# A change to a kernel

A Trainium2 kernel in raw Bass. Each change is traced through the code before it is run; then its result is given, and at the end why.

## The inputs

The reference program's inputs, by name, type and shape:

~~~text
x: float32 [4, 1024, 256]
ctx_768: float32 [4, 64, 192]
L0_xattn_Wq: float32 [256, 256]
L0_xattn_bq: float32 [256]
L0_xattn_Wk: float32 [192, 256]
L0_xattn_bk: float32 [256]
L0_xattn_Wv: float32 [192, 256]
L0_xattn_bv: float32 [256]
L0_ffn_Wg: float32 [8, 256]
L0_ffn_W1: float32 [8, 256, 1024]
L0_ffn_b1: float32 [8, 1024]
L0_ffn_W2: float32 [8, 1024, 256]
L0_ffn_b2: float32 [8, 256]
~~~

## The kernel

This version passes the check below. Parts that the changes do not touch are left out, as marked.

~~~python
from contextlib import ExitStack
import concourse.bass as bass
from concourse import mybir
P = 128
F32 = mybir.dt.float32
F32R = mybir.dt.float32r
BF16 = mybir.dt.bfloat16
I32 = mybir.dt.int32
ALU = mybir.AluOpType
ACT = mybir.ActivationFunctionType
AX = mybir.AxisListType
EPS = 1e-5
ROUNDER = 12582912.0
TOP_K = 2
CAP_RATIO = 1.05
def upto(value):
    return max(value, 0) if isinstance(value, int) else value
def xattn_moe(nc, x, ctx, Wq, bq, Wk, bk, Wv, bv, Wg, W1, b1, W2, b2, out):
    B, S, D = x.shape
    T = B * S
    KEYS, CD = ctx.shape[1:]
    E, _, H = W1.shape
    C = int(round(TOP_K * T * CAP_RATIO / E))
    TILES = T // P
    PAIRS = TILES // 2
    PB = PAIRS // B
    KD = D // P
    HC = H // P
    CR = CD - P
    ST = -(-C // P)
    UT = 3
    UE = ST // UT
    LAST = (C - (ST - 1) * P + 1) // 2 * 2
    SLOTS = ST * P
    MOST = SLOTS + C - 1 - ((ST - 1) * P + LAST)
    UNITS = E * UE
    BODY = 2 * UE
    ROW = D + E
    NT = E * ST
    KG = KEYS + E + 1
    XW = ROW + 1
    XR = 8
    STEPS = PAIRS + 6
    RR = 6
    X1 = 4
    CH = 8
    EARLY = TILES - CH
    assert TILES == 4 * CH
    CHOICES = TOP_K * E
    CHUNKS = TILES // CH
    BIG = 8192
    HALF_ROW = (P - 1) / (2.0 * P)
    assert (ST - 1) * P + LAST <= MOST < SLOTS and CHOICES * TILES == 512 and CHOICES * CH == P and T + P <= BIG
    assert KD == 2 and PB == 4 and ST % UT == 0 and UE == 3 and KEYS == 64 and P < CD <= 2 * P and TILES % 2 == 0
    with ExitStack() as stack:
        def sb(name, shape, dt=F32):
            return stack.enter_context(nc.sbuf_tensor(name, shape, dt))
        def sem(name):
            return stack.enter_context(nc.semaphore(name))
        rows_dram = nc.dram_tensor("rows_scratch", (T + P, ROW), F32).ap()
        bank = [stack.enter_context(nc.psum_tensor(f"bank{i}", [P, 512], F32)) for i in range(8)]
# ... lines 62 to 64 left out
        ident = sb("ident", [P, P])
        zeros = sb("zeros", [P, ROW])
        b1_sb = sb("b1_sb", [E * HC, P])
        b1T = sb("b1T", [P, E * HC])
        slot_token = sb("slot_token", [P, NT], I32)
        unit_token = sb("unit_token", [P, BODY, UT], I32)
        w1_raw = sb("w1_raw", [P, KD, H])
        w2_raw = sb("w2_raw", [P, HC, D])
# ... lines 73 to 78 left out
        def tmp(name, shape, dt=F32):
            return early.enter_context(nc.sbuf_tensor(name, shape, dt))
# ... lines 81 to 88 left out
        before = tmp("before", [P, P], BF16)
        ones_bf = tmp("ones_bf", [P, P], BF16)
        later = tmp("later", [P, CHUNKS * P], BF16)
# ... lines 92 to 143 left out
        same = tmp("same", [P, TILES, E])
# ... lines 145 to 149 left out
        count = tmp("count", [P, CHUNKS, TOP_K, CH])
        slot = tmp("slot", [P, CHUNKS, TOP_K, CH])
        slot_lo = tmp("slot_lo", [P, CHUNKS, TOP_K, CH], BF16)
        tile_of = tmp("tile_of", [P, CHUNKS, TOP_K, CH], BF16)
# ... lines 154 to 185 left out
        xg_copied = sem("xg_copied")
        ssq_made, var1_made, rstd1_made = sem("ssq_made"), sem("var1_made"), sem("rstd1_made")
        score_scaled = sem("score_scaled")
        probs_made, pT_made, pT_copied, att_made = sem("probs_made"), sem("pT_made"), sem("pT_copied"), sem("att_made")
        pinv_made, x1_made, stats2_made, mv2_made = sem("pinv_made"), sem("x1_made"), sem("stats2_made"), sem("mv2_made")
        var2_made, rstd2_made, shift2_made = sem("var2_made"), sem("rstd2_made"), sem("shift2_made")
        rows0_made, rows1_made = sem("rows0_made"), sem("rows1_made")
        x1_stored = [sem(f"x1_stored{i}") for i in range(X1)]
        rows_stored = [sem(f"rows_stored{i}") for i in range(RR // 2)]
        gmax_made, gsub_made, gexp_made, gsum_made, ginv_made, rows_gated = (
            sem("gmax_made"), sem("gsub_made"), sem("gexp_made"), sem("gsum_made"), sem("ginv_made"),
            sem("rows_gated"))
        route = sem("route")
        mean_col_made = sem("mean_col_made")
        same_choice_made = sem("same_choice_made")
        counts_made, counts_copied, place_made = sem("counts_made"), sem("counts_copied"), sem("place_made")
        iota_scaled = sem("iota_scaled")
        token_rows_made = sem("token_rows_made")
        tile_hot_made, hot_made, hot_free = sem("tile_hot_made"), sem("hot_made"), sem("hot_free")
        table_made, slots_ready = sem("table_made"), sem("slots_ready")
        w1_in, w2_in = sem("w1_in"), sem("w2_in")
        b2_in = [sem("b2_in0"), sem("b2_in1")]
        w1_hi_made, w1_lo_made, w2_hi_made, w2_lo_made = sem("w1_hi_made"), sem("w1_lo_made"), sem("w2_hi_made"), sem("w2_lo_made")
        rows_in = [sem(f"rows_in{i}") for i in range(3)]
        first_in = [sem(f"first_in{i}") for i in range(UT)]
        gelu_loaded = sem("gelu_loaded")
        unit_token_made, gate_copied = sem("unit_token_made"), sem("gate_copied")
        turned, in_hi_made, in_lo_made = sem("turned"), sem("in_hi_made"), sem("in_lo_made")
        up_made, gelu_made, h_hi_made, h_lo_made = sem("up_made"), sem("gelu_made"), sem("h_hi_made"), sem("h_lo_made")
        down_made, y_summed, y_ready, y_added = sem("down_made"), sem("y_summed"), sem("y_ready"), sem("y_added")
        x_pairs = x.rearrange("b s d -> (b s) d").rearrange("(n t p) d -> n p t d", t=2, p=P)
        out_pairs = out[0:T, :].rearrange("(n t p) d -> n p t d", t=2, p=P)
        rows_batches = rows_dram[0:T, :].rearrange("(n t p) d -> n p t d", t=4, p=P)
        w1_view = W1.rearrange("e (k p) h -> e p k h", p=P)
        w2_view = W2.rearrange("e (c p) d -> e p c d", p=P)
        def one(view, i):
            if isinstance(i, int):
                return view[i]
            names = "abc"[:len(view.shape) - 1]
            return view[bass.ds(i, 1)].rearrange(f"o {' '.join(names)} -> (o {names[0]}) {' '.join(names[1:])}")
        def cols(ap, start, size):
            return ap[:, start:start + size] if isinstance(start, int) else ap[:, bass.ds(start, size)]
        def due(s, lag):
            return 0 <= s - lag < PAIRS
        def batch_due(s, lag):
            batch, rest = divmod(s - lag - 5, 2)
            return batch if rest == 0 and 1 <= batch <= TILES // 4 else None
        def routing_due(s, lag):
            chunk, rest = divmod(s - 10 - lag, CH // 2)
            return chunk if rest == 0 and 0 <= chunk < CHUNKS - 1 else None
        def stored(p):
            return rows_stored[p % RR // 2], 16 * (p // RR + 1)
        def steps_of_part3(eng, step):
            with eng.Fori(0, UNITS // BODY - 1) as it:
                for u in range(BODY):
                    step(it, u, False)
            for u in range(BODY):
                step(UNITS // BODY - 1, u, True)
        def tile_rows(u, j):
            return LAST if u % UE == UE - 1 and j == UT - 1 else P
        def token_rows(u, j):
            return C - (ST - 1) * P if u % UE == UE - 1 and j == UT - 1 else P
        def unit_cols(u):
            return (UT - 1) * P + tile_rows(u, UT - 1)
        assert B == 4
        routed = []
        block = stack.enter_context(nc.Block())
        @block.sync
        def _(sp):
            def load_x(pair, ring):
                sp.dma_start(x_sb[:, ring, :, 0:D], x_pairs[pair]).then_inc(x_in[ring], 16)
            sp.dma_start(ctx_sb[:, :, 0:CD], ctx.rearrange("b k c -> (b k) c").rearrange("(n p) c -> p n c", p=P)).then_inc(ctx_in, 16)
            sp.dma_start(wk_sb[:, 0, 0:D], Wk[0:P, :]).then_inc(wk_in, 16)
            sp.dma_start(wk_sb[0:CR, 1, 0:D], Wk[P:CD, :]).then_inc(wk_in, 16)
            sp.dma_start(wg_sb[:], Wg).then_inc(wg_in, 16)
            sp.dma_start(b1_sb[:], b1.rearrange("e (c p) -> (e c) p", p=P)).then_inc(b1_in, 16)
            sp.dma_start(wv_sb[:, 0, 0:D], Wv[0:P, :]).then_inc(wv_in, 16)
            sp.dma_start(wv_sb[0:CR, 1, 0:D], Wv[P:CD, :]).then_inc(wv_in, 16)
            sp.dma_start(bv_sb[:, 0:D], bv.rearrange("(o d) -> o d", o=1).to_broadcast([P, D])).then_inc(wv_in, 16)
            sp.wait_ge(zeroed, 1)
            for i, done in enumerate(x1_stored + rows_stored):
                part = slice(P * i // 7, P * (i + 1) // 7)
                sp.dma_start(rows_dram[T + part.start:T + part.stop, :], zeros[part, :]).then_inc(done, 16)
            def load_w1(e):
                sp.dma_start(w1_raw[:], one(w1_view, e)).then_inc(w1_in, 16)
            def load_w2(e):
                sp.dma_start(w2_raw[:], one(w2_view, e)).then_inc(w2_in, 16)
            def load_b2(e, ring):
                sp.dma_start(b2_wide[:, ring], (b2[e:e + 1] if isinstance(e, int) else b2[bass.ds(e, 1)]).to_broadcast([P, D])).then_inc(b2_in[ring], 16)
            def store_rows(batch):
                sp.wait_ge(rows_gated, batch)
                first = 2 * (batch - 1) % RR
                sp.dma_start(rows_batches[batch - 1], rows[:, first:first + 2].rearrange("p n t d -> p (n t) d")).then_inc(rows_stored[first // 2], 16)
            for pair in range(1, XR):
                load_x(pair, pair)
            load_w1(0)
            load_w2(0)
            load_b2(0, 0)
            for pair in range(PAIRS):
                sp.wait_ge(x1_made, pair + 1)
                if pair + XR < PAIRS:
                    load_x(pair + XR, pair % XR)
                sp.dma_start(out_pairs[pair], x1[:, pair % X1, :, 0:D]).then_inc(x1_stored[pair % X1], 16)
                if batch_due(pair + 4, 1) is not None:
                    store_rows(batch_due(pair + 4, 1))
            for batch in (TILES // 4 - 1, TILES // 4):
                store_rows(batch)
            def step3(it, u, last):
                e = 2 * it + u // UE
                if last and u >= UE:
                    return
                if u % UE == 0:
                    sp.wait_ge(w1_hi_made, 4 * e + 4)
                    sp.wait_ge(w1_lo_made, 4 * e + 4)
                    load_w1(e + 1)
                    sp.wait_ge(w2_hi_made, 4 * e + 4)
                    sp.wait_ge(w2_lo_made, 4 * e + 4)
                    load_w2(e + 1)
                    sp.wait_ge(y_summed, UT * UE * e + UT)
                    load_b2(e + 1, (u // UE + 1) % 2)
            sp.wait_ge(rows_in[1], 16 * UT)
            steps_of_part3(sp, step3)
            sp.wait_ge(y_added, 16 * (UT * UNITS + UT))
        @block.gpsimd
        def _(pool):
            n = 0
            def const(ins):
                nonlocal n
                n += 1
                ins.then_inc(consts, 1)
            small = dict(allow_small_or_imprecise_dtypes=True)
            pool.sem_inc(rows0_made, 1)
            pool.wait_ge(zeroed, 2)
            const(pool.affine_select(out=ident[:], in_=ones[:], compare_op=ALU.is_equal, fill=0.0, base=0, pattern=[[-1, P]], channel_multiplier=1))
            const(pool.memset(minus_half[:], -0.5))
            for start, stop in ((0, 48), (48, 96), (96, P)):
                pool.dma_start(out[T + start:T + stop, :], zeros[start:stop, 0:D]).then_inc(y_added, 16)
            pool.memset(a_sb[:, :, :, KG - 1:KG], -float(D) ** -1.5).then_inc(mean_col_made, 1)
            pool.memset(v_sb[:], 0.0).then_inc(values_zeroed, 1)
            const(pool.memset(gathered[:], 0.0))
            pool.wait_ge(consts, n)
            def routing_constants(part):
                if part == 0:
                    pool.iota(expert_no[:, 0], [[0, TILES], [ST, E]], base=-NT, channel_multiplier=0, **small).then_inc(filled, 1)
                    pool.iota(expert_no[:, 1], [[0, TILES], [-ST, E]], base=NT + 1, channel_multiplier=0, **small).then_inc(filled, 1)
                    pool.iota(row0[:], [[0, 1]], base=0, channel_multiplier=1, **small).then_inc(routing_consts, 1)
                if part == 1:
                    pool.wait_ge(filled, 2)
                    pool.tensor_scalar(first_slot[:, 0], expert_no[:, 0], 1.0, -HALF_ROW, ALU.mult, ALU.add).then_inc(routing_consts, 1)
                    pool.tensor_scalar(first_slot[:, 1], expert_no[:, 1], 1.0, HALF_ROW - (C - 1.0) / P, ALU.mult, ALU.add).then_inc(routing_consts, 1)
                if part == 2:
                    pool.iota(iota_odd[:], [[2, P], [0, CH]], base=1 - P, channel_multiplier=0, **small).then_inc(routing_consts, 1)
                    pool.iota(trash[:], [[0, 1]], base=T - BIG, channel_multiplier=1, **small).then_inc(routing_consts, 1)
                if part == 3:
                    pool.iota(iota_tile[:, 0], [[1, NT], [0, CH]], base=-NT, channel_multiplier=0, **small).then_inc(routing_consts, 1)
                    pool.iota(iota_tile[:, 1], [[-1, NT], [0, CH]], base=NT + 1, channel_multiplier=0, **small).then_inc(routing_consts, 1)
                if part == 4:
                    pool.iota(tile_no[:, 0], [[1, TILES]], base=-3 * BIG // P, channel_multiplier=0, **small).then_inc(routing_consts, 1)
                    pool.iota(tile_no[:, 1], [[1, TILES]], base=-2 * BIG // P, channel_multiplier=0, **small).then_inc(routing_consts, 1)
                    pool.memset(ones_bf[:], 1.0).then_inc(routing_consts, 1)
                    pool.memset(before[:], 1.0 / P).then_inc(filled, 1)
                if part == 5:
                    pool.wait_ge(filled, 3)
                    pool.affine_select(out=before[:], in_=before[:], compare_op=ALU.is_gt, fill=0.0, base=0, pattern=[[1, P]], channel_multiplier=-1).then_inc(routing_consts, 1)
                if part in (6, 7):
                    k = part - 6
# ... lines 352 to 384 left out
            def unit_tokens(it, u):
                unit, index = BODY * it + u, u % BODY
                pool.tensor_copy(unit_token[:, index], cols(slot_token, UT * unit, UT)).then_inc(unit_token_made, 1)
            def gather(it, u, j):
                ring, index, n_rows = u % 3, u % BODY, tile_rows(u, j)
                if j == 0:
                    pool.wait_ge(unit_token_made, BODY * it + u + 1)
                    pool.sem_inc(pool_waits, 1)
                pool.indirect_dma_start(
                    gathered[0:n_rows, ring, j, :], None, rows_dram[:, :],
                    bass.IndirectOffsetOnAxis(ap=unit_token[0:n_rows, index, j:j + 1], axis=0),
                ).then_inc(rows_in[ring], 16)
            for p in range(PAIRS - RR, PAIRS, 2):
                pool.wait_ge(rows_stored[p % RR // 2], 16 * (p // RR + 2))
            for ring in range(X1):
                pool.wait_ge(x1_stored[ring], 16 * (PAIRS // X1 + 1))
            pool.wait_ge(slots_ready, 1)
            for u in range(3):
                for j in range(UT):
                    n_rows = tile_rows(u, j)
                    pool.indirect_dma_start(
                        gathered[0:n_rows, u, j, :], None, rows_dram[:, :],
                        bass.IndirectOffsetOnAxis(ap=slot_token[0:n_rows, UT * u + j:UT * u + j + 1], axis=0),
                    ).then_inc(rows_in[u] if u else first_in[j], 16)
            for u in range(3):
                unit_tokens(0, u)
            def step3(it, u, last):
                unit = BODY * it + u
                more = not last or u + 3 < BODY
                if more:
                    pool.wait_ge(turned, unit + 1)
                    pool.wait_ge(gate_copied, unit + 1)
                    unit_tokens(it, u + 3)
                for j in range(UT):
                    if more:
                        gather(it, u + 3, j)
                    n_rows, tile = token_rows(u, j), UT * unit + j
                    pool.wait_ge(y_ready, tile + UT + 1)
                    pool.wait_ge(y_added, 16 * (tile + UT))
                    pool.sem_inc(pool_waits, 1)
                    pool.indirect_dma_start(
                        out[:, :], bass.IndirectOffsetOnAxis(ap=unit_token[0:n_rows, u, j:j + 1], axis=0),
                        y_out[0:n_rows, j, :], None, compute_op=ALU.add,
                    ).then_inc(y_added, 16)
            steps_of_part3(pool, step3)
        @block.scalar
        def _(act):
            act.sem_inc(rows1_made, 1)
            act.dma_start(wq_sb[:], Wq.rearrange("(k p) h -> p k h", p=P)).then_inc(wq_in, 16)
            with nc.allow_non_contiguous_dma(reason="two columns of 128 biases"):
                act.dma_start(bk_sb[:], bk.rearrange("(k p) -> p k", p=P)).then_inc(bk_in, 16)
                act.dma_start(x_sb[:, 0, :, 0:D], x_pairs[0]).then_inc(x_in[0], 16)
                act.dma_start(bq_sb[:], bq.rearrange("(k p) -> p k", p=P)).then_inc(bq_in, 16)
                act.dma_start(bv_col[:], bv.rearrange("(k p) -> p k", p=P)).then_inc(bv_in, 16)
            act.wait_ge(zeroed, 2)
            act.wait_ge(bq_in, 16)
            for k in range(KD):
                act.activation(bq_wide[:, k], ones[:], ACT.Copy, scale=bq_sb[:, k:k + 1]).then_inc(bq_wide_made, 1)
            act.wait_ge(bv_in, 16)
            for k in range(KD):
                act.activation(bv_wide[:, k], ones[:], ACT.Copy, scale=bv_col[:, k:k + 1]).then_inc(bv_wide_made, 1)
            def w1_high(e, par, b):
                w1h, raw = (a[:].rearrange("p k (b h) -> p (k b) h", b=2) for a in (w1_hi[par], w1_raw))
                act.copy(w1h[:, b], raw[:, b]).then_inc(w1_hi_made, 1)
            def w2_high(e, par, b):
                w2h, raw = (a[:].rearrange("p (b c) d -> p b (c d)", b=4) for a in (w2_hi[par], w2_raw))
                act.copy(w2h[:, b], raw[:, b]).then_inc(w2_hi_made, 1)
            def token_rows(chunk, k):
                act.wait_ge(tile_hot_made, 2 * chunk + k + 1)
                if chunk > 1:
                    act.wait_ge(hot_free, 2 * (chunk - 2) + k + 1)
                act.activation(tokens_hot[:, chunk % 2, k, 0], tile_hot[:, chunk % 2, k], ACT.Copy, scale=row0[:]).then_inc(token_rows_made, 1)
            def copy_counts(chunk):
                act.wait_ge(counts_made, chunk + 1)
                act.copy(tile_counts[:, P * chunk:P * (chunk + 1)], ps_count).then_inc(counts_copied, 1)
            def gate_exp(batch):
                act.wait_ge(gsub_made, batch)
                cut = slice(4 * (batch - 1), 4 * batch)
                act.activation(gexp[:, cut], gsub[:, cut], ACT.Exp).then_inc(gexp_made, 1)
            def step1(s):
# ... lines 465 to 479 left out
                if due(s, 1):
# ... lines 481 to 484 left out
                    for t in range(2):
                        ins = act.activation(squares[:, p % 2, t], x_sb[:, p % XR, t, 0:D], ACT.Square, scale=float(D) ** -0.5, bias=x_sb[:, p % XR, t, ROW:XW], accum_out=ssq[:, p % 2, t:t + 1])
                    ins.then_inc(ssq_made, 1)
                if due(s, 2):
# ... lines 489 to 497 left out
                if due(s, 5):
                    p = s - 5
                    act.wait_ge(shift2_made, p + 1)
                    act.wait_ge(*stored(p))
                    act.activation(rows[:, p % RR, 1], x1[:, p % X1, 1], ACT.Identity, scale=rstd2[:, p % 2, 1:2], bias=shift2[:, p % 2, 1:2]).then_inc(rows1_made, 1)
                if 4 <= s < 4 + TOP_K:
                    act.wait_ge(routing_consts, 4)
                    act.activation(iota_slot[:, s - 4], iota_odd[:], ACT.Copy, scale=(0.5 / P, -0.5 / P)[s - 4]).then_inc(iota_scaled, 1)
                if batch_due(s, 0) is not None:
                    gate_exp(batch_due(s, 0))
                if routing_due(s, 1) is not None:
                    copy_counts(routing_due(s, 1))
                for k in range(TOP_K):
                    if routing_due(s, 3 + k) is not None:
                        token_rows(routing_due(s, 3 + k), k)
                if 8 <= s < 16:
# ... lines 514 to 518 left out
            for s in range(STEPS):
                step1(s)
            token_rows(CHUNKS - 2, 1)
            copy_counts(CHUNKS - 1)
            for k in range(TOP_K):
                token_rows(CHUNKS - 1, k)
            act.wait_ge(small_copied, 3)
            act.activation(trash_gelu[:], b1T[:, 0:1], ACT.Gelu).then_inc(gelu_loaded, 1)
            def input_high(it, u):
                unit, N = BODY * it + u, unit_cols(u)
                for k in range(KD):
                    act.wait_ge(turned, unit + 1)
                    act.wait_ge(up_made, upto(HC * (unit - 1) + 1))
                    act.copy(in_hi[u % 2][:, k, 0:N], ps_turn[k][:, 0:N]).then_inc(in_hi_made, 1)
            def gelu(it, u, c):
                unit, N = BODY * it + u, unit_cols(u)
                e, chunk = 2 * it + u // UE, HC * u + c
                n = HC * unit + c
                act.wait_ge(up_made, n + 2)
                act.wait_ge(h_lo_made, upto(n - 2))
                act.sem_inc(act_waits, 1)
                act.activation(h_f32[:, chunk % 3, 0:N], ps_up[chunk % 3][:, 0:N], ACT.Gelu, bias=cols(b1T, HC * e + c, 1)).then_inc(gelu_made, 1)
            input_high(0, 0)
            for c in range(HC):
                if c == HC // 2:
                    input_high(0, 1)
                gelu(0, 0, c)
            def scale(it, u, j):
                unit, m = BODY * it + u, tile_rows(u, j)
                act.wait_ge(y_added, 16 * (UT * unit + j + 1))
                act.wait_ge(y_summed, UT * (unit + 1) + j + 1)
                act.sem_inc(act_waits, 1)
                act.activation(y_out[0:m, j], y_sum[0:m, j], ACT.Copy, scale=gate_of[0:m, u % 3, j:j + 1]).then_inc(y_ready, 1)
            def step3(it, u, last):
                unit = BODY * it + u
                e, par = 2 * it + u // UE, (u // UE + 1) % 2
                for c in range(HC):
                    if not last or u + 1 < BODY:
                        gelu(it, u + 1, c)
                    if c % 2 == 1 and (not last or u < UE):
                        if u % UE == 0:
                            act.wait_ge(w1_in, 16 * (e + 2))
                            act.wait_ge(up_made, HC * unit + 1)
                            w1_high(e + 1, par, c // 2)
                        if u % UE == 1:
                            act.wait_ge(w2_in, 16 * (e + 2))
                            act.wait_ge(down_made, upto(UT * (unit - 1) + 1))
                            w2_high(e + 1, par, c // 2)
                    if c == 4:
                        scale(it, u, 0)
                    if c == 5 and (not last or u + 2 < BODY):
                        input_high(it, u + 2)
                    if c == 7:
                        scale(it, u, 1)
                scale(it, u, 2)
            steps_of_part3(act, step3)
        @block.vector
        def _(dve):
            for begun in (y_summed, y_ready):
                dve.sem_inc(begun, UT)
            dve.memset(zeros[:], 0.0).then_inc(zeroed, 1)
            dve.memset(ones[:], 1.0).then_inc(zeroed, 1)
            dve.memset(ctx_sb[:, :, CD:2 * P], 0.0).then_inc(padded, 1)
            dve.memset(wk_sb[CR:P, 1, :], 0.0).then_inc(padded, 1)
            dve.memset(wv_sb[CR:P, 1, :], 0.0).then_inc(padded, 1)
            dve.memset(zeros_bf[:], 0.0).then_inc(zeroed, 1)
# ... lines 585 to 613 left out
            def key_biases():
                dve.wait_ge(prep_pe, 8)
                dve.tensor_copy(c_sb[:], bank[7][:, 0:B * KEYS]).then_inc(c_copied, 1)
            def value_weights():
                dve.wait_ge(prep_pe, 9)
                dve.tensor_copy(wvT[:], bank[3][:].rearrange("p (k i) -> p k i", k=KD)).then_inc(wvT_copied, 1)
            def value_gates():
                dve.wait_ge(prep_pe, 10)
                dve.wait_ge(wv_in, 48)
                dve.tensor_copy(wv_sb[:, :, D:ROW], bank[4][:, 0:2 * E].rearrange("p (n e) -> p n e", n=2)).then_inc(vg_copied, 1)
                dve.tensor_copy(bv_sb[:, D:ROW], bank[4][:, 2 * E:3 * E]).then_inc(vg_copied, 1)
            def values(two):
                dve.wait_ge(prep_pe, 11 + two)
                dve.wait_ge(vg_copied, 2)
                dve.wait_ge(values_zeroed, 1)
                for b in (2 * two, 2 * two + 1):
                    made = slice(b % 2 * KEYS, (b % 2 + 1) * KEYS)
                    for t in range(2):
                        dve.tensor_tensor(v_sb[t * KEYS:(t + 1) * KEYS, b, t], bank[5 + 2 * two][made, 0:ROW], bv_sb[made], ALU.add).then_inc(values_made, 1)
            n = 0
            def then(ins, meanwhile=lambda: None):
                nonlocal n
                n += 1
                ins.then_inc(route, 1)
                meanwhile()
                dve.wait_ge(route, n)
            def by_chunk(ap, c0, c1):
                return ap[:, CH * c0:CH * c1].rearrange("p (c t) e -> p c t e", t=CH)
            def by_row(ap, c0, c1):
                return ap[:, CH * c0:CH * c1].rearrange("p (c t) e -> p c (t e)", t=CH)
            def wide(ap):
                return ap.rearrange("p c (t o) -> p c t o", o=1).to_broadcast([*ap.shape, E])
            def choose_first(c0, c1, meanwhile=lambda: None):
                first, starts = choice[:, c0:c1, 0], by_chunk(first_slot[:, 0], c0, c1)
                then(dve.scalar_tensor_tensor(out=by_row(same, c0, c1), in0=by_row(gsub, c0, c1), scalar=0.0, in1=by_row(first_slot[:, 0], c0, c1), op0=ALU.is_equal, op1=ALU.mult))
                then(dve.tensor_reduce(first, by_chunk(same, c0, c1), AX.X, ALU.min))
                then(dve.tensor_tensor(hot[:, c0:c1, 0], starts, wide(first), ALU.is_equal), meanwhile)
                then(dve.scalar_tensor_tensor(out=by_row(rest, c0, c1), in0=hot[:, c0:c1, 0].rearrange("p c t e -> p c (t e)"), scalar=-2.0, in1=by_row(gexp, c0, c1), op0=ALU.mult, op1=ALU.add))
            def choose_second(c0, c1, meanwhile=lambda: None):
                some, left, most = by_chunk(same, c0, c1), by_chunk(rest, c0, c1), best[:, c0:c1]
                second, starts = choice[:, c0:c1, 1], by_chunk(first_slot[:, 1], c0, c1)
                then(dve.tensor_reduce(most, left, AX.X, ALU.max))
                then(dve.tensor_tensor(some, left, wide(most), ALU.is_equal), meanwhile)
                then(dve.tensor_tensor(some, some, starts, ALU.mult))
                then(dve.tensor_reduce(second, some, AX.X, ALU.max))
                then(dve.tensor_tensor(hot[:, c0:c1, 1], starts, wide(second), ALU.is_equal))
            def slots(c0, c1, meanwhile=lambda: None):
                def flat(ap):
                    return ap[:, c0:c1].rearrange("p c k t -> p (c k t)")
                dve.wait_ge(place_made, c1)
                then(dve.tensor_tensor(picked[:, c0:c1].rearrange("p c k t e -> p (c k t e)"), ps_place[:, P * c0:P * c1], hot[:, c0:c1].rearrange("p c k t e -> p (c k t e)"), ALU.mult), meanwhile)
                then(dve.tensor_reduce(count[:, c0:c1].rearrange("p c k t -> p (c k) t"), picked[:, c0:c1].rearrange("p c k t e -> p (c k) t e"), AX.X, ALU.add))
                then(dve.scalar_tensor_tensor(out=flat(slot), in0=flat(count), scalar=float(MOST) / P, in1=flat(choice), op0=ALU.min, op1=ALU.add))
                then(dve.tensor_scalar(flat(tile_of), flat(slot), ROUNDER, -ROUNDER, ALU.add, ALU.add))
                then(dve.tensor_tensor(flat(slot_lo), flat(slot), flat(tile_of), ALU.subtract))
            def of_chunk(row, chunk, size):
                return over(row[:, CH * chunk:CH * (chunk + 1)], size)
            def over(row, size):
                return row.rearrange("p (o n) -> p o n", o=1).to_broadcast([P, size, CH])
            def tile_ones(chunk, k):
                if chunk > 1:
                    dve.wait_ge(hot_free, 2 * (chunk - 2) + k + 1)
                dve.tensor_tensor(tile_hot[:, chunk % 2, k], iota_tile[:, k], over(tile_of[:, chunk, k], NT), ALU.is_equal).then_inc(tile_hot_made, 1)
            def slot_ones(chunk, k):
                dve.tensor_tensor(slot_hot[:, chunk % 2, k], iota_slot[:, k], over(slot_lo[:, chunk, k], P), ALU.is_equal)
            def tile_numbers(chunk, k):
                dve.wait_ge(tile_hot_made, 2 * chunk + k + 1)
                dve.tensor_tensor(tokens_hot[:, chunk % 2, k, 1], tile_hot[:, chunk % 2, k], of_chunk(tile_no[:, k], chunk, NT), ALU.mult).then_inc(hot_made, 1)
            def one_hots(chunk, k):
                tile_ones(chunk, k)
                slot_ones(chunk, k)
                tile_numbers(chunk, k)
            def gate_max(batch, logits):
                r = batch % 2
                dve.tensor_reduce(gmax[:, r], logits, AX.X, ALU.max).then_inc(gmax_made, 1)
            def gate_sub(batch, logits):
                r, cut = batch % 2, slice(4 * (batch - 1), 4 * batch)
                dve.wait_ge(gmax_made, batch)
                dve.tensor_tensor(gsub[:, cut], logits, gmax[:, r].rearrange("p (t o) -> p t o", o=1).to_broadcast([P, 4, E]), ALU.subtract).then_inc(gsub_made, 1)
            def gate_sum(batch):
                dve.wait_ge(gexp_made, batch)
                dve.tensor_reduce(gsum[:, batch % 2], gexp[:, 4 * (batch - 1):4 * batch], AX.X, ALU.add).then_inc(gsum_made, 1)
            def gate_inverse(batch):
                dve.wait_ge(gsum_made, batch)
                dve.reciprocal(ginv[:, batch % 2], gsum[:, batch % 2]).then_inc(ginv_made, 1)
            def gate_rows(batch):
                first = 2 * (batch - 1) % RR
                dve.wait_ge(ginv_made, batch)
                inv = ginv[:, batch % 2].rearrange("p (t o) -> p t o", o=1).to_broadcast([P, 4, E])
                dve.tensor_tensor(rows[:, first:first + 2, :, D:ROW].rearrange("p n t e -> p (n t) e"), gexp[:, 4 * (batch - 1):4 * batch], inv, ALU.mult).then_inc(rows_gated, 1)
            def gate_logits(batch):
                first = 2 * (batch - 1) % RR
                return rows[:, first:first + 2, :, D:ROW].rearrange("p n t e -> p (n t) e")
            def step1(s):
                if due(s, 4):
# ... lines 709 to 747 left out
                batch, gated = batch_due(s, 0), batch_due(s, 1)
                if batch is not None:
                    dve.wait_ge(rows0_made, 2 * batch + 1)
                    dve.wait_ge(rows1_made, 2 * batch + 1)
                    gate_max(batch, gate_logits(batch))
                if gated is not None:
                    gate_sum(gated)
                if due(s, 4):
# ... lines 756 to 761 left out
                    ins.then_inc(mv2_made, 1)
                if batch is not None:
                    gate_sub(batch, gate_logits(batch))
                if gated is not None:
                    gate_inverse(gated)
                if s == 0:
# ... lines 768 to 771 left out
                if s in (2, 4):
                    values(s // 2 - 1)
                if routing_due(s, 0) is not None:
                    chunk = routing_due(s, 0)
                    if chunk == 0:
# ... lines 777 to 781 left out
                    routed.append(n)
                if gated is not None:
                    gate_rows(gated)
                if routing_due(s, 2) is not None:
                    chunk = routing_due(s, 2)
                    slots(chunk, chunk + 1)
                    one_hots(chunk, 0)
                if routing_due(s, 3) is not None:
                    one_hots(routing_due(s, 3), 1)
            for s in range(STEPS):
                step1(s)
            last, chunk = TILES // 4, CHUNKS - 1
            dve.wait_ge(gexp_made, last)
            choose_first(chunk, CHUNKS)
            choose_second(chunk, CHUNKS)
            routed.append(n)
            gate_sum(last)
            gate_inverse(last)
            gate_rows(last)
            slots(chunk, CHUNKS)
            for k in range(TOP_K):
                one_hots(chunk, k)
            def w1_low(e, par, b):
                w1h, w1l, raw = (a[:].rearrange("p k (b h) -> p (k b) h", b=2) for a in (w1_hi[par], w1_lo[par], w1_raw))
                dve.wait_ge(w1_hi_made, 4 * e + b + 1)
                dve.tensor_tensor(w1l[:, b], raw[:, b], w1h[:, b].bitcast(F32), ALU.subtract).then_inc(w1_lo_made, 1)
            def w2_low(e, par, b):
                w2h, w2l, raw = (a[:].rearrange("p (b c) d -> p b (c d)", b=4) for a in (w2_hi[par], w2_lo[par], w2_raw))
                dve.wait_ge(w2_hi_made, 4 * e + b + 1)
                dve.tensor_tensor(w2l[:, b], raw[:, b], w2h[:, b].bitcast(F32), ALU.subtract).then_inc(w2_lo_made, 1)
# ... lines 812 to 820 left out
            def input_low(it, u):
                unit, N, ring = BODY * it + u, unit_cols(u), u % 3
                e = 2 * it + u // UE
                for k in range(KD):
                    dve.wait_ge(in_hi_made, KD * unit + k + 1)
                    dve.tensor_tensor(in_lo[u % 2][:, k, 0:N], ps_turn[k][:, 0:N], in_hi[u % 2][:, k, 0:N].bitcast(F32), ALU.subtract).then_inc(in_lo_made, 1)
                gate = gathered[:, ring, :, D + e:D + e + 1] if isinstance(e, int) else gathered[:, ring, :, bass.ds(D + e, 1)]
                dve.wait_ge(y_ready, upto(UT * (unit - 2) + 1))
                dve.tensor_copy(gate_of[:, ring], gate.rearrange("p j o -> p (j o)")).then_inc(gate_copied, 1)
            def hidden_high(it, u, c):
                unit, N, chunk = BODY * it + u, unit_cols(u), HC * u + c
                dve.wait_ge(gelu_made, HC * unit + c + 1)
                dve.tensor_copy(h_hi[u % 2][:, c, 0:N], h_f32[:, chunk % 3, 0:N]).then_inc(h_hi_made, 1)
            def hidden_low(it, u, c):
                unit, N, chunk = BODY * it + u, unit_cols(u), HC * u + c
                dve.wait_ge(h_hi_made, HC * unit + c + 1)
                dve.tensor_tensor(h_lo[u % 2][:, c, 0:N], h_f32[:, chunk % 3, 0:N], h_hi[u % 2][:, c, 0:N].bitcast(F32), ALU.subtract).then_inc(h_lo_made, 1)
            def add_bias(it, u, j):
                unit, par, m = BODY * it + u, (u // UE) % 2, tile_rows(u, j)
                tile = UT * unit + j
                if u % UE == 0 and j == 0:
                    dve.wait_ge(b2_in[par], 16 * (it + 1))
                dve.wait_ge(down_made, tile + 2)
                dve.wait_ge(y_ready, tile + 1)
                dve.tensor_tensor(y_sum[0:m, j], ps_y[j][0:m, 0:D], b2_wide[0:m, par], ALU.add).then_inc(y_summed, 1)
            input_low(0, 0)
            for c in range(HC):
                if c == HC // 2:
                    input_low(0, 1)
                hidden_high(0, 0, c)
                if c:
                    hidden_low(0, 0, c - 1)
            hidden_low(0, 0, HC - 1)
            def step3(it, u, last):
                unit, e, par = BODY * it + u, 2 * it + u // UE, (u // UE + 1) % 2
                more = not last or u + 1 < BODY
                if more:
                    dve.wait_ge(down_made, upto(UT * unit + 1))
                for c in range(HC):
                    if more:
                        hidden_high(it, u + 1, c)
                        if c:
                            hidden_low(it, u + 1, c - 1)
                    if c % 2 == 1 and (not last or u < UE):
                        if u % UE == 0:
                            w1_low(e + 1, par, c // 2)
                        if u % UE == 1:
                            w2_low(e + 1, par, c // 2)
                    if c == 3:
                        add_bias(it, u, 0)
                    if c == 6:
                        add_bias(it, u, 1)
                        if not last or u + 2 < BODY:
                            input_low(it, u + 2)
                if more:
                    hidden_low(it, u + 1, HC - 1)
                add_bias(it, u, 2)
            steps_of_part3(dve, step3)
        @block.tensor
        def _(pe):
            for begun in (up_made, down_made):
                pe.sem_inc(begun, 1)
            pe.wait_ge(ctx_in, 16)
            pe.wait_ge(consts, 1)
            pe.wait_ge(padded, 3)
            for c in range(2):
                for n in range(2):
                    ins = pe.transpose(bank[0][:, c * B * KEYS + n * P:c * B * KEYS + (n + 1) * P], ctx_sb[:, n, c * P:(c + 1) * P], ident[:])
            ins.then_inc(prep_pe, 1)
            pe.wait_ge(wq_in, 16)
            for i in range(KD):
                for h in range(KD):
                    ins = pe.transpose(bank[1][:, h * D + i * P:h * D + (i + 1) * P], wq_sb[:, i, h * P:(h + 1) * P], ident[:])
            ins.then_inc(prep_pe, 1)
            pe.wait_ge(wk_in, 32)
            pe.wait_ge(ctxT_copied, 1)
            for h in range(KD):
                for c in range(2):
                    ins = pe.matmul(bank[2 + h][:, 0:B * KEYS], wk_sb[:, c, h * P:(h + 1) * P], ctxT[:, c, :], start=(c == 0), stop=(c == 1))
                ins.then_inc(prep_pe, 1)
            pe.wait_ge(b1_in, 16)
            pe.wait_ge(wg_centred, 3)
            pe.transpose(bank[0][:, 0:E * HC], b1_sb[:], ident[0:E * HC, 0:E * HC])
            for k in range(KD):
                ins = pe.transpose(bank[0][:, E * HC + k * E:E * HC + (k + 1) * E], wg_mid[:, k * P:(k + 1) * P], ident[0:E, 0:E])
            ins.then_inc(prep_pe, 1)
# ... lines 907 to 912 left out
            def key_biases():
                pe.wait_ge(bq_wide_made, KD)
                for h in range(KD):
                    ins = pe.matmul(bank[7][:, 0:B * KEYS], bq_wide[:, h, :], keyT[:, h, :], start=(h == 0), stop=(h == KD - 1))
                ins.then_inc(prep_pe, 1)
            def value_weights():
                pe.wait_ge(wv_in, 48)
                for h in range(KD):
                    for c in range(2):
                        ins = pe.transpose(bank[3][:, (2 * h + c) * P:(2 * h + c + 1) * P], wv_sb[:, c, h * P:(h + 1) * P], ident[:])
                ins.then_inc(prep_pe, 1)
            def value_gates():
                pe.wait_ge(wvT_copied, 1)
                pe.wait_ge(bv_wide_made, KD)
                for c in range(2):
                    for h in range(KD):
                        pe.matmul(bank[4][:, c * E:(c + 1) * E], wvT[:, h, c * P:(c + 1) * P], wgT[:, h, :], start=(h == 0), stop=(h == KD - 1))
                for h in range(KD):
                    ins = pe.matmul(bank[4][:, 2 * E:3 * E], bv_wide[:, h, :], wgT[:, h, :], start=(h == 0), stop=(h == KD - 1))
                ins.then_inc(prep_pe, 1)
            def values(two):
                if two == 0:
                    pe.wait_ge(vg_copied, 2)
                    pe.wait_ge(c_copied, 1)
                    pe.wait_ge(a_copied, KD)
                for c in range(2):
                    ins = pe.matmul(bank[5 + 2 * two][:, 0:ROW], ctxT[:, c, two * P:(two + 1) * P], wv_sb[:, c, :], start=(c == 0), stop=(c == 1))
                ins.then_inc(prep_pe, 1)
            def keep_warm(n):
                for _ in range(n):
                    pe.matmul(ps_zeros, zeros_bf[:, 0:P], zeros_bf[:, 0:2 * P], start=True, stop=True)
            def step1(s):
# ... lines 945 to 958 left out
                if due(s, 3):
                    p = s - 3
                    pe.wait_ge(probs_made, p + 1)
                    pe.wait_ge(pT_copied, p)
                    if routing_due(s, 2) is not None:
                        pe.wait_ge(counts_copied, routing_due(s, 2) + 1)
                    pe.transpose(ps_pT, prob[:, p % 2].rearrange("p t k -> p (t k)"), ident[:]).then_inc(pT_made, 1)
# ... lines 966 to 988 left out
                if s == 6:
                    pe.wait_ge(values_made, 2 * B)
                    pe.matmul(ps_place[:], zeros_bf[:, 0:P], zeros_bf[:], start=True, stop=False, skip_group_check=True)
                    pe.matmul(ps_table[:, 0:4 * NT], zeros_bf[:, 0:P], zeros_bf[:, 0:4 * NT], start=True, stop=False, skip_group_check=True)
                if routing_due(s, 2) is not None:
                    place_chunk(routing_due(s, 2))
                for k in range(TOP_K):
                    if routing_due(s, 4 + k) is not None:
                        add_to_table(routing_due(s, 4 + k), k)
                if 4 <= s < PAIRS:
                    keep_warm(7)
                if routing_due(s, 1) is not None:
                    count_chunk(routing_due(s, 1))
            def rank_in_tile(c0, c1):
                pe.matmul(ps_place[:, P * c0:P * c1], before[:], hot[:, c0:c1].rearrange("p c k t e -> p (c k t e)"), start=False, stop=False, skip_group_check=True)
            def count_tiles(chunk):
                return pe.matmul(ps_count, hot[:, chunk].rearrange("p k t e -> p (k t e)"), ones_bf[:], start=True, stop=True)
            def add_earlier(chunk):
                return pe.matmul(ps_place[:, P * chunk:], tile_counts[:, P * chunk:P * (chunk + 1)], later[:, 0:P * (CHUNKS - chunk)], start=False, stop=False, skip_group_check=True)
            def add_to_table(chunk, k):
                tokens = tokens_hot[:, chunk % 2, k].rearrange("p a c n -> p n (a c)")
                pe.wait_ge(hot_made, 2 * chunk + k + 1)
                pe.wait_ge(token_rows_made, 2 * chunk + k + 1)
                for n in range(CH):
                    ins = pe.matmul(ps_table[:, 2 * k * NT:2 * (k + 1) * NT], slot_hot[:, chunk % 2, k, :, n], tokens[:, n], start=False, stop=False, skip_group_check=True)
                ins.then_inc(hot_free, 1)
            def count_chunk(chunk):
                pe.wait_ge(route, routed[chunk])
                pe.wait_ge(counts_copied, chunk)
                count_tiles(chunk).then_inc(counts_made, 1)
                rank_in_tile(chunk, chunk + 1)
            def place_chunk(chunk):
                pe.wait_ge(counts_copied, chunk + 1)
                add_earlier(chunk).then_inc(place_made, 1)
# ... lines 1023 to 1032 left out
            def turn(it, u):
                unit, ring = BODY * it + u, u % 3
                pe.wait_ge(rows_in[ring], 16 * UT * (2 * it + u // 3 + (ring > 0)))
                pe.wait_ge(in_lo_made, KD * unit)
                for k in range(KD):
                    for j in range(UT):
                        m = tile_rows(u, j)
                        ins = pe.transpose(ps_turn[k][:, j * P:j * P + m], gathered[0:m, ring, j, k * P:(k + 1) * P], ident[0:m, 0:m])
                ins.then_inc(turned, 1)
            def up(it, u, c):
                unit, N, e, par = BODY * it + u, unit_cols(u), 2 * it + u // UE, (u // UE) % 2
                if u % UE == 0 and c == 0:
                    pe.wait_ge(w1_hi_made, 4 * e + 4)
                    pe.wait_ge(w1_lo_made, 4 * e + 4)
                chunk, cut = HC * u + c, slice(c * P, (c + 1) * P)
                to = ps_up[chunk % 3][:, 0:N]
                pe.wait_ge(gelu_made, upto(HC * unit + c - 2))
                for k in range(KD):
                    hi, lo = in_hi[u % 2][:, k, 0:N], in_lo[u % 2][:, k, 0:N]
                    if c == 0:
                        pe.wait_ge(in_hi_made, KD * unit + k + 1)
                    pe.matmul(to, w1_hi[par][:, k, cut], hi, start=(k == 0), stop=False)
                    pe.matmul(to, w1_lo[par][:, k, cut], hi, start=False, stop=False)
                    if c == 0:
                        pe.wait_ge(in_lo_made, KD * unit + k + 1)
                    ins = pe.matmul(to, w1_hi[par][:, k, cut], lo, start=False, stop=(k == KD - 1))
                ins.then_inc(up_made, 1)
            def down(it, u, part):
                unit, e, par = BODY * it + u, 2 * it + u // UE, (u // UE) % 2
                if u % UE == 0 and part == 0:
                    pe.wait_ge(w2_hi_made, 4 * e + 4)
                    pe.wait_ge(w2_lo_made, 4 * e + 4)
                for q in range(UT * part, UT * (part + 1)):
                    j, c = q // HC, q % HC
                    m = tile_rows(u, j)
                    to = ps_y[j][0:m, 0:D]
                    if c == 0:
                        pe.wait_ge(y_summed, UT * unit + j + 1)
                    if j == 0:
                        pe.wait_ge(h_lo_made, HC * unit + c + 1)
                    hi, lo = (h[u % 2][:, c, j * P:j * P + m] for h in (h_hi, h_lo))
                    pe.matmul(to, hi, w2_hi[par][:, c, :], start=(c == 0), stop=False)
                    pe.matmul(to, hi, w2_lo[par][:, c, :], start=False, stop=False)
                    ins = pe.matmul(to, lo, w2_hi[par][:, c, :], start=False, stop=(c == HC - 1))
                    if c == HC - 1:
                        ins.then_inc(down_made, 1)
            keep_warm(48)
            for j in range(UT):
                pe.wait_ge(first_in[j], 16)
                for k in range(KD):
                    ins = pe.transpose(ps_turn[k][:, j * P:(j + 1) * P], gathered[:, 0, j, k * P:(k + 1) * P], ident[:])
                if j < UT - 1:
                    keep_warm(5)
            ins.then_inc(turned, 1)
            keep_warm(5)
            for c in range(HC):
                if c == HC // 2:
                    turn(0, 1)
                up(0, 0, c)
            def step3(it, u, last):
                for c in range(HC):
                    if not last or u + 1 < BODY:
                        up(it, u + 1, c)
                    if c == HC // 2 and (not last or u + 2 < BODY):
                        turn(it, u + 2)
                    down(it, u, c)
            steps_of_part3(pe, step3)
_INS = ["x", "ctx_768", "L0_xattn_Wq", "L0_xattn_bq", "L0_xattn_Wk", "L0_xattn_bk", "L0_xattn_Wv", "L0_xattn_bv",
        "L0_ffn_Wg", "L0_ffn_W1", "L0_ffn_b1", "L0_ffn_W2", "L0_ffn_b2"]
def kernel(**inputs):
    import numpy as _np
    import concourse.bacc as _bacc
    from concourse import mybir as _mybir
    from concourse.bass_utils import run_bass_kernel_spmd as _run
    nc = _bacc.Bacc("TRN2", target_bir_lowering=False, num_devices=1)
    arrays, args = {}, []
    for name in _INS:
        a = _np.ascontiguousarray(inputs[name])
        arrays[f"in_{name}_dram"] = a
        args.append(nc.dram_tensor(f"in_{name}_dram", a.shape, _mybir.dt.from_np(a.dtype), kind="ExternalInput").ap())
    B, S, D = inputs["x"].shape
    args.append(nc.dram_tensor("out_0_dram", (B * S + P, D), _mybir.dt.float32, kind="ExternalOutput").ap())
    xattn_moe(nc, *args)
    r = _run(nc, [arrays], core_ids=[0])
    return r.results[0]["out_0_dram"][:B * S].reshape(B, S, D)
~~~

## The check

Each version is built for the chip and then run in the instruction-level simulator with its race detector on. The run must end, and the outputs must be finite and agree with the reference within bounds. A version can fail by a data race, a semaphore race, a deadlock, NaN or inf, wrong values, a read of memory that it has not written, or a refusal by the build. The simulator fills memory that was never written with NaN and refuses most reads of bytes that still belong to an earlier tile. The race detector takes semaphore waits and drains, with what follows from them, as order. Queue order serves between TensorE's matmuls and transposes, except in the row-tile case below; on another engine it does not order a compute instruction's write after an earlier compute instruction's read, whatever the distance. It also counts as data races, when nothing orders them, two engines on one PSUM bank and 32-partition quadrant, reads included; two matmuls from different row tiles of one tiling mode into one bank and quadrant; and two Pool instructions in which different Q7 cores both read or both write the same 16 partitions, the cores being counted from each operand's start partition. A wait on an engine's compute instruction covers its earlier compute instructions. Most reads of SBUF or PSUM bytes last written under another tensor's name are refused, padding included.

## Change 1, to the kernel above

~~~diff
--- before.py
+++ after.py
@@ -212,7 +212,8 @@
         unit_token_made, gate_copied = sem("unit_token_made"), sem("gate_copied")
         turned, in_hi_made, in_lo_made = sem("turned"), sem("in_hi_made"), sem("in_lo_made")
         up_made, gelu_made, h_hi_made, h_lo_made = sem("up_made"), sem("gelu_made"), sem("h_hi_made"), sem("h_lo_made")
-        down_made, y_summed, y_ready, y_added = sem("down_made"), sem("y_summed"), sem("y_ready"), sem("y_added")
+        down_made, y_summed, y_ready = sem("down_made"), sem("y_summed"), sem("y_ready")
+        y_added = [sem(f"y_added{j}") for j in range(UT)]
         x_pairs = x.rearrange("b s d -> (b s) d").rearrange("(n t p) d -> n p t d", t=2, p=P)
         out_pairs = out[0:T, :].rearrange("(n t p) d -> n p t d", t=2, p=P)
         rows_batches = rows_dram[0:T, :].rearrange("(n t p) d -> n p t d", t=4, p=P)
@@ -305,7 +306,8 @@
                     load_b2(e + 1, (u // UE + 1) % 2)
             sp.wait_ge(rows_in[1], 16 * UT)
             steps_of_part3(sp, step3)
-            sp.wait_ge(y_added, 16 * (UT * UNITS + UT))
+            for j in range(UT):
+                sp.wait_ge(y_added[j], 16 * (UNITS + 1))
         @block.gpsimd
         def _(pool):
             n = 0
@@ -318,8 +320,8 @@
             pool.wait_ge(zeroed, 2)
             const(pool.affine_select(out=ident[:], in_=ones[:], compare_op=ALU.is_equal, fill=0.0, base=0, pattern=[[-1, P]], channel_multiplier=1))
             const(pool.memset(minus_half[:], -0.5))
-            for start, stop in ((0, 48), (48, 96), (96, P)):
-                pool.dma_start(out[T + start:T + stop, :], zeros[start:stop, 0:D]).then_inc(y_added, 16)
+            for j, (start, stop) in enumerate(((0, 48), (48, 96), (96, P))):
+                pool.dma_start(out[T + start:T + stop, :], zeros[start:stop, 0:D]).then_inc(y_added[j], 16)
             pool.memset(a_sb[:, :, :, KG - 1:KG], -float(D) ** -1.5).then_inc(mean_col_made, 1)
             pool.memset(v_sb[:], 0.0).then_inc(values_zeroed, 1)
             const(pool.memset(gathered[:], 0.0))
@@ -420,12 +422,14 @@
                         gather(it, u + 3, j)
                     n_rows, tile = token_rows(u, j), UT * unit + j
                     pool.wait_ge(y_ready, tile + UT + 1)
-                    pool.wait_ge(y_added, 16 * (tile + UT))
+                    if u % UE == 0 and j == 0:
+                        for slot in range(UT):
+                            pool.wait_ge(y_added[slot], 16 * (unit + 1))
                     pool.sem_inc(pool_waits, 1)
                     pool.indirect_dma_start(
                         out[:, :], bass.IndirectOffsetOnAxis(ap=unit_token[0:n_rows, u, j:j + 1], axis=0),
                         y_out[0:n_rows, j, :], None, compute_op=ALU.add,
-                    ).then_inc(y_added, 16)
+                    ).then_inc(y_added[j], 16)
             steps_of_part3(pool, step3)
         @block.scalar
         def _(act):
@@ -545,7 +549,7 @@
                 gelu(0, 0, c)
             def scale(it, u, j):
                 unit, m = BODY * it + u, tile_rows(u, j)
-                act.wait_ge(y_added, 16 * (UT * unit + j + 1))
+                act.wait_ge(y_added[j], 16 * (unit + 1))
                 act.wait_ge(y_summed, UT * (unit + 1) + j + 1)
                 act.sem_inc(act_waits, 1)
                 act.activation(y_out[0:m, j], y_sum[0:m, j], ACT.Copy, scale=gate_of[0:m, u % 3, j:j + 1]).then_inc(y_ready, 1)
~~~

### Trace

1. Hunks in order.
 - Semaphores: `y_added` becomes a list of UT = 3 semaphores.
 - sync: the single tail wait becomes three waits of `16 * (UNITS + 1)`.
 - gpsimd prologue: the three zero-row DMAs into `out[T + start:T + stop]` each increment their own `y_added[j]`.
 - gpsimd `step3`: the wait `y_added, 16 * (tile + UT)` before every scatter goes. In its place stand waits on all three semaphores, only where `u % UE == 0 and j == 0`. The scatter increments `y_added[j]`.
 - scalar `scale`: it waits `y_added[j], 16 * (unit + 1)`.
 No buffer, shape or bank changes.

2. Sizes. `TILES == 4 * CH` gives 32 tiles and T = 4096. `CHOICES * TILES == 512` gives CHOICES = 16 and E = 8. C = round(2 * 4096 * 1.05 / 8) = 1075, ST = 9, UE = 3, UNITS = 24, BODY = 6. LAST = 52, and the last tile scatters C - 1024 = 51 rows. There are 72 scatter-adds, nine per expert.

3. Names. The new loop variable `slot` inside gpsimd's `step3` is local to that function. The SBUF tensor `slot` is used by the vector engine's `slots`, another closure, so nothing is clobbered. Every printed use of `y_added` is now indexed, and there are two more semaphores.

4. Counts and deadlock. Each zero DMA gives `y_added[j]` = 16. At unit 0, j = 0 the waits are for 16 on all three, met by the prologue. `scale(0, 0, 0)` waits for 16, also met. Unit 1: `scale` for j waits for 32, which is the zero DMA plus scatter (0, j). Scatter (0, j) needs `y_ready` >= j + 4, that is, the three begun by the vector engine plus j + 1 scales of unit 0. Unit 3: Pool waits for 64, the prologue plus units 0 to 2, all issued earlier on Pool. At the end 16 * 25 = 400 is 1 + 24 increments of 16. No wait asks for an increment that depends on itself.

5. Can different increments meet one wait? The Trainium skill's DMA page warns that two DMAs in flight on one semaphore can satisfy a wait early. Scatter (unit, j) is issued after `y_ready` reached `tile + UT + 1`, so after `scale(unit, j)`. That scale waited `y_added[j]` for `16 * (unit + 1)`, so scatter (unit - 1, j) had landed. At most one DMA is in flight per semaphore. The split closes that question.

6. Does removing the per-scatter wait expose `y_out`? `scale(unit, j)` overwrites `y_out[:, j]` and waits `act.wait_ge(y_added[j], 16 * (unit + 1))`, so the previous reader of that slot has finished. Closed.

7. Does it expose `unit_token`? In step u, Pool rewrites `unit_token[:, (u + 3) % BODY]`, last used by the scatters of unit - 3. Before that, the scatter at (unit - 1, j = 2) waited for `y_ready`, which follows `scale(unit - 1, 0..2)`, and these waited for all scatters of unit - 2. By the same chain unit - 3 is complete. The gathers that read the index there were awaited through `rows_in` by the PE and then `turned`. Closed.

8. Across experts, a token may be in two experts and its `out` row is accumulated twice. At units 0, 3, 6, ... Pool waits for all three semaphores at `16 * (unit + 1)`, so every scatter of the previous expert has landed. The x1 stores and zero rows were awaited too. Closed.

9. Within one expert: which scatters are ordered now? Take the expert of units 0 to 2, tiles 0 to 8. Before, tile 1 waited for 16 * 4, which included tile 0's scatter. Now tile 1 waits only for `y_ready` >= 5. That follows `scale(0, 0, 1)`, which needs `y_added[1]` >= 16 (the zero DMA) and `y_summed`. Nothing there waits on scatter 0. Tile 3 follows tile 0 through `y_added[0]`, but tiles t and t + 1 (and t + 2) have no order. Pool queue order does not help: the Trainium skill says DMAs through one engine are not ordered with each other.

10. Do neighbouring scatters then touch the same bytes? The destination operand is `out[:, :]` with `compute_op=ALU.add`, so each reads and writes rows named by `unit_token`. For real tokens the second choice differs from the first (`rest` subtracts 2 where `hot` is set), so a token occurs once per expert and its rows are disjoint.

11. Unfilled slots are different. `trash` is an iota with `base=T - BIG, channel_multiplier=1`, a value that depends only on the partition, and `out` has P extra rows from T. The line decoding the table into `slot_token` is left out, but the constants and 128 trash rows leave one trash row per partition, shared by all tiles. The uniqueness holds within one DMA, not between tiles.

12. When do two neighbours share a trash row? First choices fill upwards from `first_slot[:, 0]`; second choices use -ST, `HALF_ROW - (C - 1.0) / P` and the scale `-0.5 / P`, so they fill downwards from slot C - 1. The empty range is contiguous, C minus the expert's tokens. If it exceeds 128, slots s and s + 128 are at the same partition of tiles t and t + 1, and both accumulate into one row `out[T + p]`. The mean load is 8192 / 8 = 1024, with 51 empty slots; a load below 947, only 8 percent under the mean, suffices. Nothing printed balances the router over eight experts, so some expert that light is likely though not proved.

13. What would such a pair cost? The zero rows give a gate of 0, and `kernel` returns only `[:B * S]`, so the values stay right. The fault is the unordered read-modify-write of the same DRAM bytes, which the skill also names as a lost update. If the detector takes the access as the whole operand `out[:, :]`, the pair is unordered whatever the tokens.

14. Remaining places: the sync tail covers all 24 scatters per j; operands and engines are unchanged; the build has nothing new to refuse.

15. Weighing. Semaphore counts, `y_out` and `unit_token` close on waits. The open place is neighbouring scatter-adds of one expert into `out`, unordered since the removed wait, overlapping in trash rows with a lightly loaded expert. The forecast is a data race on DRAM; a pass would require every expert to leave at most 128 empty slots and a detector that goes by the actual rows.

Verdict before the run: it fails with a data race (chance of passing: 36 in 100).

### Result

The version failed with a data race.

~~~text
RaceCondition: Single-core race (core 0)
READ(out_0_dram) without proper synchronization with prior op WRITE(out_0_dram) that updates y_added0 to 48, but this READ only waited on y_added0 >= 32. Both are SDMA packets (numbered per (queue, engine) ring, over the whole run, in the order their producers registered them): prior is packet #19 on SWDGE queue 0 (qPoolDynamic) engine 10; current is packet #21 on SWDGE queue 0 (qPoolDynamic) engine 10: same ring (engine 10), but no packet from #19 up to (not including) #21 carries DMB, and a bit on the later packet itself orders nothing before it. Remedy: DMB on the earlier packet (or one bet [cut]
Prior Instruction I-621 :  PL DMACopy out=[dt.float32@out_0_dram_set:[[256, 4224], [1, 256]]] in=[dt.float32@y_out_set:[[768, 128], [1, 256]], dt.int32@unit_token_set+3:[[18, 128], [1, 1]], R[Pool_last_index_619]] queue=qPoolDynamic mode=Copy oob_is_err=True cce_op=AluOpType.add single_packet=False ant_dge_precooked=False  update:S[y_added0]+=16
Current Instruction I-631 :  PL DMACopy out=[dt.float32@out_0_dram_set:[[256, 4224], [1, 256]]] in=[dt.float32@y_out_set+256:[[768, 128], [1, 256]], dt.int32@unit_token_set+4:[[18, 128], [1, 1]], R[Pool_last_index_629]] queue=qPoolDynamic mode=Copy oob_is_err=True cce_op=AluOpType.add single_packet=False ant_dge_precooked=False  update:S[y_added1]+=16
~~~

## Why change 1 failed

Another version passed the same check. Against the failing version (the hunks that bear on the fault; 5 others are left out):

~~~diff
--- before.py
+++ after.py
@@ -212,8 +212,7 @@
         unit_token_made, gate_copied = sem("unit_token_made"), sem("gate_copied")
         turned, in_hi_made, in_lo_made = sem("turned"), sem("in_hi_made"), sem("in_lo_made")
         up_made, gelu_made, h_hi_made, h_lo_made = sem("up_made"), sem("gelu_made"), sem("h_hi_made"), sem("h_lo_made")
-        down_made, y_summed, y_ready = sem("down_made"), sem("y_summed"), sem("y_ready")
-        y_added = [sem(f"y_added{j}") for j in range(UT)]
+        down_made, y_summed, y_ready, y_added = sem("down_made"), sem("y_summed"), sem("y_ready"), sem("y_added")
         x_pairs = x.rearrange("b s d -> (b s) d").rearrange("(n t p) d -> n p t d", t=2, p=P)
         out_pairs = out[0:T, :].rearrange("(n t p) d -> n p t d", t=2, p=P)
         rows_batches = rows_dram[0:T, :].rearrange("(n t p) d -> n p t d", t=4, p=P)
@@ -320,8 +318,8 @@
             pool.wait_ge(zeroed, 2)
             const(pool.affine_select(out=ident[:], in_=ones[:], compare_op=ALU.is_equal, fill=0.0, base=0, pattern=[[-1, P]], channel_multiplier=1))
             const(pool.memset(minus_half[:], -0.5))
-            for j, (start, stop) in enumerate(((0, 48), (48, 96), (96, P))):
-                pool.dma_start(out[T + start:T + stop, :], zeros[start:stop, 0:D]).then_inc(y_added[j], 16)
+            for start, stop in ((0, 48), (48, 96), (96, P)):
+                pool.dma_start(out[T + start:T + stop, :], zeros[start:stop, 0:D]).then_inc(y_added, 16)
             pool.memset(a_sb[:, :, :, KG - 1:KG], -float(D) ** -1.5).then_inc(mean_col_made, 1)
             pool.memset(v_sb[:], 0.0).then_inc(values_zeroed, 1)
             const(pool.memset(gathered[:], 0.0))
@@ -422,14 +420,12 @@
                         gather(it, u + 3, j)
                     n_rows, tile = token_rows(u, j), UT * unit + j
                     pool.wait_ge(y_ready, tile + UT + 1)
-                    if u % UE == 0 and j == 0:
-                        for slot in range(UT):
-                            pool.wait_ge(y_added[slot], 16 * (unit + 1))
+                    pool.wait_ge(y_added, 16 * (tile + UT))
                     pool.sem_inc(pool_waits, 1)
                     pool.indirect_dma_start(
                         out[:, :], bass.IndirectOffsetOnAxis(ap=unit_token[0:n_rows, u, j:j + 1], axis=0),
                         y_out[0:n_rows, j, :], None, compute_op=ALU.add,
-                    ).then_inc(y_added[j], 16)
+                    ).then_inc(y_added, 16)
             steps_of_part3(pool, step3)
         @block.scalar
         def _(act):
~~~

Two accumulating scatters into `out` are in flight with no wait between them. Operand offsets identify them: I-621 uses `unit_token_set+3` and `y_out_set`, so u = 1, j = 0 (tile 3); I-631 uses `+4` and `y_out_set+256`, so u = 1, j = 1 (tile 4).

`y_added0` reaches 16 by the zero DMA, 32 by unit 0 and 48 by I-621. Pool's own semaphore loop runs only where `u % UE == 0 and j == 0`, so at unit 1 it is skipped. I-631 follows only `y_ready`; through `scale(1, 0)` that implies `y_added0 >= 32`, never 48.

The message supplies the rule: sharing a ring orders nothing here, because no packet from the earlier one up to the later one carries DMB. The Trainium skill agrees that DMAs through one engine are unordered and that an accumulate's update can be lost.

The third printed hunk restores `pool.wait_ge(y_added, 16 * (tile + UT))`: tile 4 then waits for 112, three zero DMAs plus tiles 0 to 3. The three printed hunks together put all increments on one semaphore. This cures the fault, because one scatter at a time is in flight.

The message prints the whole tensor `[[256, 4224], [1, 256]]`, not the rows. Harm on a chip is unclear (not run): real tokens appear disjoint within an expert, and the shared trash rows are cut off by `[:B * S]`, but the line that fills `slot_token` is left out.

The trace in hindsight. The forecast was right. Step 9 decided it: neighbouring tiles of one expert have no wait between them; the reported pair is tiles 3 and 4. The counts hold: C = 1075, LAST = 52, 72 scatters, final 16 * 25 = 400, threshold 1075 - 128 = 947. Steps 11 and 12 rest partly on the left-out line that fills `slot_token` and on a guess about router load; step 3's semaphore total was not formed, though the run shows that the version built. The result settles step 15's doubt whether the detector objects. It also speaks against the whole operand: tiles 0 and 1, which have no wait between them either (step 9), would then have been reported first; the shared bytes are likely a trash row, though no row numbers are printed.

To carry over. When a shared DMA semaphore is split per slot, check for each accumulating scatter whether a wait still covers the scatter issued just before it into the same tensor; issue order on the Pool queue supplies none.
